# Graph attention layer over edges, with self loops and a residual

A Trainium2 kernel in raw Bass, and a series of changes to it. Each change is traced through the code, then its result is given.

The kernel runs in three phases, `prologue`, `edge_loop` and `finale`, and orders its engines by hand with semaphores. The prologue takes mean and variance of each node row, applies the normalisation with a Relu, projects the rows into `xl_table` and `xr_parts`, and builds the tables for the edge walk. The edge loop gathers rows of `xl_table`, forms attention logits, and keeps per-node sums, running maxima, edge counts and radial sums in `acc`. The finale handles the 49 windows of nodes in `FBATCH` = 7 batches of `FB` = 7: `means` derives the mean edge attribute and the old maximum, the self-loop logit is formed and rescaled against that maximum, and the projected result is added to `x`. There the Vector, Scalar and Tensor queues each run `for b in range(-1, FBATCH)` with `n = b + 1`, so the front of batch `n` overlaps the back of batch `b`.

## The inputs

The reference program's inputs, by name, type and shape:

~~~text
x: float32 [6250, 256]
src: int32 [206250]
dst: int32 [206250]
edge_attr_32: float32 [206250, 32]
L0_gnn_W_n2m: float32 [128, 256]
L0_gnn_W_r2m: float32 [128, 32]
L0_gnn_Wl: float32 [128, 128]
L0_gnn_bl: float32 [128]
L0_gnn_Wr: float32 [128, 128]
L0_gnn_br: float32 [128]
L0_gnn_We: float32 [128, 128]
L0_gnn_att: float32 [8, 16]
L0_gnn_bias: float32 [128]
L0_gnn_W_m2n: float32 [256, 128]
~~~

## The kernel

This version passes the check below. Parts that the changes do not touch are left out, as marked.

~~~python
from contextlib import ExitStack
import numpy as np
import concourse.bass as bass
from concourse import mybir
FP32, BF16, I32 = mybir.dt.float32, mybir.dt.bfloat16, mybir.dt.int32
ALU, ACT, AX = mybir.AluOpType, mybir.ActivationFunctionType, mybir.AxisListType
P = 128
N, D_NODE, D_MSG, D_RBF, HEADS = 6250, 256, 128, 32, 8
D_HEAD = D_MSG // HEADS
E = 206250
TILES = 4
GROUP = TILES * P
SPLIT = 2
PIECE = GROUP // SPLIT
PT = TILES // SPLIT
PIECES = -(-E // PIECE)
OVERLAP = PIECES * PIECE - E
WINDOWS = -(-N // P)
LAST_ROWS = N - (WINDOWS - 1) * P
STEPS = -(-(PIECES + WINDOWS - 1) // SPLIT)
PARTS = 3
HC = D_HEAD + 2
MSG = HEADS * HC
CNT = MSG + 1
AGG = CNT + D_RBF
BIG = 2.0 ** 100
FAR = -2.0 ** 99
NO_NODE = 1 << 20
NO_ROW = WINDOWS * P
EPS = 1e-5
SLOPE = 0.2
RING = 24
SRING = 8
MRING = 3
UNROLL = 48
BATCH = 8
BATCHES = -(-STEPS // BATCH)
MASK_ROWS = BATCHES * BATCH
WALK = SPLIT * MASK_ROWS
META_ROWS = WALK - (WINDOWS - 1)
CHUNKS = -(-MASK_ROWS // P)
LAG = BATCH + 9
ROWS = BATCH * HEADS
SEQ = 2 * SPLIT * BATCH + 1
MASK = PIECE + 1
FIRST = MASK
LAST = FIRST + PIECE
MASKS = LAST + PIECE + 3
XCHUNKS = 6
WRING = 4
FB = 7
FBATCH = WINDOWS // FB
assert FB * FBATCH == WINDOWS
def sweep(eng, start, lo, hi, end, ring, unroll):
    rounds = (hi - lo) // unroll
    for k in range(start, lo):
        yield k, k % ring, k // ring
    with eng.Fori(0, rounds) as b:
        for i in range(lo, lo + unroll):
            yield b * unroll + i, i % ring, b * (unroll // ring) + i // ring
    for k in range(lo + rounds * unroll, end):
        yield k, k % ring, k // ring
def inside(j, count):
    return not isinstance(j, int) or 0 <= j < count
def one(k):
    return slice(k, k + 1) if isinstance(k, int) else bass.DynSlice(k, 1)
def entries(nc, engine, tab, k, top):
    at_k = slice(SPLIT * k, SPLIT * k + SPLIT) if isinstance(k, int) else bass.DynSlice(SPLIT * k, SPLIT)
    _, values = nc.values_load_multi_w_load_instructions(
        tab[0:1, at_k], engines=[engine], min_val=0, max_val=top,
        skip_runtime_bounds_check_because="the prologue counts the walk's windows and edges within these bounds")
    return values
def parts_of(parts, w, i):
    return parts[:, one(w), i].rearrange("p a d -> p (a d)")
def settled(eng, value):
    return value if isinstance(value, int) else eng.snap(eng.to_reg(value))
def high(words):
    return words.bitcast(BF16).rearrange("p (c two) -> p c two", two=2)[:, :, 1]
def at(tile, w):
    if isinstance(w, int):
        return tile[:, w]
    return tile[:, bass.DynSlice(w, 1), :].rearrange("p a d -> p (a d)")
def gat_kernel(nc, x, src, dst, edge_attr, W_n2m, W_r2m, Wl, bl, Wr, br, We, att, bias, W_m2n, out):
    xl_table = nc.dram_tensor("xl_table", (WINDOWS * P + 1, D_MSG), FP32, kind="Internal").ap()
    meta_dram = nc.dram_tensor("meta_dram", (META_ROWS, 3, PIECE), I32, kind="Internal").ap()
    slot_dram = nc.dram_tensor("slot_dram", (MASK_ROWS, GROUP), BF16, kind="Internal").ap()
    masks_dram = nc.dram_tensor("masks_dram", (WALK, MASKS), BF16, kind="Internal").ap()
    with ExitStack() as ctx:
        def sb(name, shape, dt=FP32):
            return ctx.enter_context(nc.sbuf_tensor(name, shape, dt))
# ... lines 91 to 106 left out
        banks = ctx.enter_context(nc.psum_tensor("banks", [P, 8, 512], FP32))
# ... lines 108 to 116 left out
def prologue(nc, banks, xl_table, meta_dram, slot_dram, masks_dram, inputs,
# ... lines 118 to 124 left out
    with ExitStack() as ctx:
        def sb(name, shape, dt=FP32):
            return ctx.enter_context(nc.sbuf_tensor(name, shape, dt))
        def sem(name):
            return ctx.enter_context(nc.semaphore(name))
# ... lines 130 to 172 left out
        mv = sb("mv", [P, WINDOWS, 2])
        var_eps = sb("var_eps", [P, WINDOWS])
        std = sb("std", [P, WINDOWS])
        rstd = sb("rstd", [P, WINDOWS])
        shift = sb("shift", [P, WINDOWS])
        h = sb("h", [P, 2, D_NODE])
        hT = sb("hT", [P, 2, D_NODE])
        x_in = [sem(f"x_in{i}") for i in range(XCHUNKS + 1)]
        masks_out = [sem(f"masks_out{i}") for i in (0, 1)]
        meta_out, far_out, slots_out, halo_in = map(sem, ("meta_out", "far_out", "slots_out", "halo_in"))
        lr_out = [sem(f"lr_out{i}") for i in range(WRING)]
        weights_in, lasts_in = map(sem, ("weights_in", "lasts_in"))
        rows_in = [sem(f"rows_in{i}") for i in (0, 1)]
        ones_ready, ident_zero, ident_ready, iotas_int, iotas_ready, pads_ready, x_tail_zero, far_ready = map(
            sem, ("ones_ready", "ident_zero", "ident_ready", "iotas_int", "iotas_ready", "pads_ready",
                  "x_tail_zero", "far_ready"))
        ident16_ready, wT_done, wT_ready, w_prod, w_copied = map(
            sem, ("ident16_ready", "wT_done", "wT_ready", "w_prod", "w_copied"))
        ends_set, runs_ready, starts_ready, firsts_ready, masks_ready = map(
            sem, ("ends_set", "runs_ready", "starts_ready", "firsts_ready", "masks_ready"))
        halo_set, head_set, pad_set, att_placed, w2_set, w2_ready = map(
            sem, ("halo_set", "head_set", "pad_set", "att_placed", "w2_set", "w2_ready"))
        lasts_ready, lasts_spread, counted, clipped, first_ready, begun_ready, walk_spread, walk_done, \
            tabs_ready = map(sem, ("lasts_ready", "lasts_spread", "counted", "clipped", "first_ready",
                                   "begun_ready", "walk_spread", "walk_done", "tabs_ready"))
        col_set, col_ready, base_ready, piece_ready, keys_ready, conv_ready, slots_ready, tab_done, tab_copied = map(
            sem, ("col_set", "col_ready", "base_ready", "piece_ready", "keys_ready", "conv_ready", "slots_ready",
                  "tab_done", "tab_copied"))
        bn_done, mv_done, var_done, std_done, rstd_done, shift_done = map(
            sem, ("bn_done", "mv_done", "var_done", "std_done", "rstd_done", "shift_done"))
        h_ready, hT_done, hT_ready, proj_done, lr_ready, hi_ready, rest_ready, mid_ready, lo_ready = map(
            sem, ("h_ready", "hT_done", "hT_ready", "proj_done", "lr_ready", "hi_ready", "rest_ready", "mid_ready",
                  "lo_ready"))
        ctx.callback(nc.all_engine_barrier, sems_to_clear=range(x_in[0].num, lo_ready.num + 1))
        block = ctx.enter_context(nc.Block())
        hT_ps, proj_ps = [banks[:, i] for i in (0, 1)], [banks[:, i] for i in (2, 3)]
        wps, cps = [banks[:, i] for i in (4, 5)], [banks[:, i] for i in (6, 7)]
        col_ps = banks[:, 7, WALK // 2:WALK // 2 + CHUNKS * SPLIT]
        tab_ps = [banks[:, i].rearrange("p (t r) -> p t r", t=TILES) for i in range(4)]
        n_weights = 5 + TILES + 5
        n_meta = 10
        chunk_rows = [min(P, MASK_ROWS - c * P) for c in range(CHUNKS)]
        col_parts = ((slice(0, P), slice(0, (CHUNKS - 1) * SPLIT)),
                     (slice(0, chunk_rows[-1]), slice((CHUNKS - 1) * SPLIT, CHUNKS * SPLIT)))
        @block.sync
        def _(sp):
            xw = x[0:full_w * P, :].rearrange("(w p) d -> p w d", p=P)
            for c in range(XCHUNKS):
                sp.dma_start(x_sb[:, c * xc:(c + 1) * xc, :], xw[:, c * xc:(c + 1) * xc, :]).then_inc(x_in[c], 16)
            sp.wait_ge(x_tail_zero, 1)
            sp.dma_start(x_sb[0:LAST_ROWS, full_w, :], x[full_w * P:N, :]).then_inc(x_in[XCHUNKS], 16)
            sp.wait_ge(halo_set, 2)
            sp.wait_ge(keys_ready, CHUNKS * SPLIT)
            r, c = chunk_rows[-1], CHUNKS - 1
            for to, of, there, here in ((0, GROUP, 0, 1), (GROUP + 1, 1, 1, 0)):
                for n, chunks in ((P, slice(0, c)), (r, slice(c, CHUNKS))):
                    sp.dma_start(keys[here:n - there, chunks, to:to + 1], keys[there:n - here, chunks, of:of + 1],
                                 allow_slow_non_contiguous=True).then_inc(halo_in, 16)
            sp.dma_start(keys[0:1, 1:CHUNKS, 0:1], keys[P - 1:P, 0:c, GROUP:GROUP + 1],
                         allow_slow_non_contiguous=True).then_inc(halo_in, 16)
            sp.dma_start(keys[P - 1:P, 0:c, GROUP + 1:], keys[0:1, 1:CHUNKS, 1:2],
# ... lines 234 to 246 left out
            for i in (0, 1):
                sp.wait_ge(masks_out[i], 16 * (CHUNKS // 2))
            sp.wait_ge(far_out, 16)
            sp.wait_ge(slots_out, 16 * CHUNKS)
            sp.wait_ge(meta_out, 16 * n_meta)
            for s in range(WRING):
                sp.wait_ge(lr_out[s], 16 * (-(-(WINDOWS - s) // WRING)))
        @block.gpsimd
        def _(pool):
# ... lines 256 to 278 left out
            pool.wait_ge(ident_ready, 1)
            nc.gpsimd.tensor_copy(ident16[:], ident[:]).then_inc(ident16_ready, 1)
            pool.wait_ge(piece_ready, 2)
            pool.wait_ge(meta_out, 16 * n_meta)
            for c, r in enumerate(chunk_rows):
# ... lines 284 to 286 left out
                for q in range(SPLIT):
                    i = c * SPLIT + q
                    pool.indirect_dma_start(out=rows[0:r, c % 2, q].rearrange("p i e -> p (i e)"), out_offset=None,
                                            in_=meta_dram.rearrange("g i e -> g (i e)"),
                                            in_offset=bass.IndirectOffsetOnAxis(ap=piece_col[0:r, i:i + 1], axis=0)
                                            ).then_inc(rows_in[c % 2], 16)
            for w, s, r in sweep(pool, 0, WRING, WINDOWS - 2, WINDOWS + 1, WRING, WRING):
                if inside(w, WINDOWS):
# ... lines 295 to 300 left out
        def _(act):
# ... lines 302 to 338 left out
            for w, s, _ in sweep(act, -2, WRING, WINDOWS - 2, WINDOWS, WRING, WRING):
                if inside(w + 2, WINDOWS):
                    if inside(w, WINDOWS):
                        act.wait_ge(hT_done, w + 1)
                    nc.scalar.activation(h[:, s % 2], at(x_sb, w + 2), ACT.Relu, bias=shift[:, one(w + 2)],
                                         scale=rstd[:, one(w + 2)]).then_inc(h_ready, 1)
                if inside(w + 1, WINDOWS):
                    act.wait_ge(hT_done, w + 2)
# ... lines 347 to 351 left out
        def _(pe):
# ... lines 353 to 370 left out
            for i in range(3):
                nc.tensor.transpose(wps[0][:, i * P:(i + 1) * P], Wlre[:, i], ident[:]).then_inc(wT_done, 1)
            for i in range(2):
                nc.tensor.transpose(wps[1][:, i * P:(i + 1) * P], Wout[:, i], ident[:]).then_inc(wT_done, 1)
            pe.wait_ge(wT_ready, 2)
            for c in range(2):
                for i in range(2):
                    nc.tensor.matmul(wps[0][:, (2 * c + i) * P:(2 * c + i + 1) * P], W1[:, c * P:(c + 1) * P],
                                     WlreT[:, i], start=True, stop=True).then_inc(w_prod, 1)
            nc.tensor.matmul(wps[1][:, 0:D_MSG], Wr2m[:].rearrange("p t k -> p (t k)"), WlreT[:, 2],
                             start=True, stop=True).then_inc(w_prod, 1)
            nc.tensor.matmul(wps[1][:, D_MSG:2 * D_MSG], ones[0:1, :], att_row[:], start=True, stop=True
                             ).then_inc(w_prod, 1)
            nc.tensor.matmul(wps[1][:, 2 * D_MSG:4 * D_MSG], ones[0:1, :], lr_row[:], start=True, stop=True
                             ).then_inc(w_prod, 1)
            for c, r in enumerate(chunk_rows):
                pe.wait_ge(conv_ready, (c + 1) * (SPLIT + 1))
# ... lines 388 to 394 left out
                mm.then_inc(tab_done, 1)
            pe.wait_ge(w_copied, 4)
            w_of = Wall[:].rearrange("p b r -> p (b r)")
            pe.wait_ge(tab_copied, 2 * CHUNKS)
            for w, s, _ in sweep(pe, -1, WRING, WINDOWS - 2, WINDOWS, WRING, WRING):
                if inside(w + 1, WINDOWS):
# ... lines 401 to 415 left out
        def _(dve):
            early = (XCHUNKS - 1) * xc
            def stats(windows):
                for w in windows:
                    if w % xc == 0:
                        dve.wait_ge(x_in[w // xc], 16)
                    nc.vector.bn_stats(bn[:, w], x_sb[:, w]).then_inc(bn_done, 1)
                    if w:
                        dve.wait_ge(bn_done, w)
                        nc.vector.bn_aggr(mv[:, w - 1], bn[:, w - 1]).then_inc(mv_done, 1)
# ... lines 426 to 453 left out
            dve.wait_ge(col_ready, 2)
            nc.vector.tensor_tensor(piece_col[:], entry_col[:], win_col[:], ALU.subtract).then_inc(piece_ready, 2)
            nc.vector.tensor_scalar(plus_base[:], win_col[:], float(P), None, ALU.mult).then_inc(base_ready, 1)
            nc.vector.tensor_scalar(minus_base[:], win_col[:], -float(P), None, ALU.mult).then_inc(base_ready, 1)
# ... lines 458 to 461 left out
            nc.vector.tensor_copy(win_tab[:], walk[0:1, 0]).then_inc(tabs_ready, 1)
            nc.vector.tensor_tensor(walk[0:1, 1], iota_s[0:1, :], walk[0:1, 0], ALU.subtract).then_inc(walk_done, 1)
            dve.wait_ge(walk_done, 3)
            nc.vector.tensor_scalar(edge_tab[:], walk[0:1, 1], float(PIECE), float(E - PIECE), ALU.mult, ALU.min
                                    ).then_inc(tabs_ready, 1)
            stats(range(early))
            dve.wait_ge(wT_done, 5)
            nc.vector.tensor_copy(WlreT[:].rearrange("p i d -> p (i d)"), wps[0][:, 0:3 * P]).then_inc(wT_ready, 1)
            nc.vector.tensor_copy(W_outT[:], wps[1][:, 0:2 * P]).then_inc(wT_ready, 1)
            dve.wait_ge(base_ready, 2)
            for c, r in enumerate(chunk_rows):
                dve.wait_ge(rows_in[c % 2], 16 * SPLIT * (c // 2 + 1))
                if c >= 2:
                    dve.wait_ge(tab_done, c - 1)
# ... lines 476 to 483 left out
            def masks_of(to, of, n):
# ... lines 485 to 489 left out
                dve.wait_ge(runs_ready, n)
                nc.vector.tensor_scalar(start, start, -BIG, None, ALU.mult).then_inc(starts_ready, 1)
                dve.wait_ge(starts_ready, n)
                inner, back = start[:, 1:PIECE], start[:, PIECE - 1:0:-1]
# ... lines 494 to 511 left out
            nc.vector.scalar_tensor_tensor(out=shift[:], in0=mv[:, :, 0], scalar=-1.0, in1=rstd[:],
                                           op0=ALU.mult, op1=ALU.mult).then_inc(shift_done, 1)
            dve.wait_ge(w_prod, 7)
            nc.vector.tensor_copy(Wall[:].rearrange("p b d -> p (b d)"), wps[0]).then_inc(w_copied, 1)
            nc.vector.tensor_copy(Wc[:], wps[1][:, 0:D_MSG]).then_inc(w_copied, 1)
            nc.vector.tensor_copy(att_bc[:], wps[1][:, D_MSG:2 * D_MSG]).then_inc(w_copied, 1)
            nc.vector.tensor_copy(lr_bias[:], wps[1][:, 2 * D_MSG:4 * D_MSG]).then_inc(w_copied, 1)
            dve.wait_ge(w_copied, 4)
            nc.vector.memset(Wc2[:], 0.0).then_inc(w2_set, 1)
            dve.wait_ge(w2_set, 1)
# ... lines 522 to 531 left out
            for w, s, r in sweep(dve, 0, WRING, WINDOWS - 2, WINDOWS + 2, WRING, WRING):
# ... lines 533 to 539 left out
                if inside(w - 1, WINDOWS):
                    dve.wait_ge(hi_ready, w)
                    nc.vector.tensor_tensor(rest[:, (s - 1) % WRING], lr_sb[:, (s - 1) % WRING, D_MSG:],
                                            parts_of(xr_parts, w - 1, 0), ALU.subtract).then_inc(rest_ready, 1)
                if inside(w - 2, WINDOWS):
                    dve.wait_ge(mid_ready, w - 1)
                    nc.vector.tensor_tensor(parts_of(xr_parts, w - 2, 2), rest[:, (s - 2) % WRING],
                                            parts_of(xr_parts, w - 2, 1), ALU.subtract).then_inc(lo_ready, 1)
def edge_loop(nc, banks, xl_table, slot_dram, masks_dram, edge_attr,
              xr_parts, ident, ident16, ones, iota_n, node_of, att_pad, Wc2, minus_slot, src_tab, win_tab, edge_tab,
              acc):
    with ExitStack() as ctx:
        def sb(name, shape, dt=FP32):
            return ctx.enter_context(nc.sbuf_tensor(name, shape, dt))
        def sem(name):
            return ctx.enter_context(nc.semaphore(name))
# ... lines 556 to 592 left out
        FULL, GATHERED = SPLIT * 16, TILES * 16
# ... lines 594 to 603 left out
        SET_UP, ACC_PARTS = 4, 7
        TICK, Z = 3, 5
        first, last_turn = -2, STEPS + LAG + 1
        looped = (4 * BATCH - 1, STEPS - 2)
        FORTH, BACK, ENDS, CHAIN, SPREAD, RAISE, TURN, SCALE, RESCALE = 1, 2, 3, 4, 5, 6, 7, 8, 9
        def batch_at(s, r, piece):
            return None if (s - piece) % BATCH else r * (UNROLL // BATCH) + (s - piece) // BATCH - 1
        def has(b):
            return b is not None and inside(b, BATCHES)
        def by_head(row):
            return row.rearrange("o (d q) -> o d q", d=HEADS)
        def places(row):
            return by_head(row)[:, :, 1:SEQ].rearrange("o d (k e) -> o d k e", e=2)
        @block.sync
        def _(sp):
            for k, s, r in sweep(sp, 0, 4 * BATCH, STEPS, MASK_ROWS, UNROLL, UNROLL):
# ... lines 620 to 633 left out
                for h in range(SPLIT):
                    at_row = h * ROWS + s % BATCH * HEADS
                    sp.dma_start(masks[at_row:at_row + HEADS, at_m],
                                 masks_dram[one(SPLIT * k + h)].broadcast_to([HEADS, MASKS])).then_inc(masks_in[at_m], 16)
        @block.gpsimd
        def _(pool):
            for k in range(STEPS):
                if k >= RING:
                    pool.wait_ge(msg_ready, TICK * (k - RING + 1))
                for t in range(TILES):
                    e = TILES * k + t
                    pool.indirect_dma_start(out=xl_g[:, k % RING, t], out_offset=None, in_=xl_table,
                                            in_offset=bass.IndirectOffsetOnAxis(ap=src_tab[:, e:e + 1], axis=0)
                                            ).then_inc(gathers[k % RING], 16)
        @block.tensor
        def _(pe):
            pe.wait_ge(set_up, SET_UP)
            for k, s, r in sweep(pe, first, *looped, last_turn, UNROLL, UNROLL):
# ... lines 652 to 728 left out
                if has(b):
# ... lines 730 to 733 left out
                    for i in range(PT):
                        nc.tensor.transpose(turned[:, 0, i], low[:, i::PT], ident[:])
                        mm = nc.tensor.transpose(turned[:, 1, i], last_max[:, i::PT], ident[:])
                    mm.then_inc(wT_done, 1)
                    pe.wait_ge(shrink_ready, b + 1)
                    nc.tensor.matmul(factor_ps, ones[0:1, :], shrink[:], start=True, stop=True).then_inc(spread_done, 1)
        @block.scalar
        def _(act):
            for k, s, r in sweep(act, first, *looped, last_turn, UNROLL, UNROLL):
# ... lines 743 to 768 left out
                if inside(k, STEPS):
                    for h in range(SPLIT):
                        act.wait_ge(z_done, Z * k + (2, Z)[h])
                        if inside(k - 1, STEPS):
                            act.wait_ge(u_ready, Z * (k - 1) + (2, Z)[h])
                        nc.scalar.activation(relu[:, h], z_ps[h], ACT.Relu, scale=1.0 - SLOPE).then_inc(relu_ready, 2 + h)
                if inside(k + 1, STEPS):
                    act.wait_ge(rbfT_done, k + 2)
# ... lines 777 to 794 left out
        def _(dve):
            nc.vector.memset(msg[:, :, :, MSG:CNT], 1.0).then_inc(set_up, 1)
            nc.vector.memset(seq_max[:], -BIG).then_inc(set_up, 1)
            nc.vector.memset(seq_cut[:], -BIG).then_inc(set_up, 1)
            nc.vector.memset(seq_in[:], -BIG).then_inc(set_up, 1)
            dve.wait_ge(set_up, SET_UP)
            for k, s, r in sweep(dve, first, *looped, last_turn, UNROLL, UNROLL):
# ... lines 802 to 841 left out
                if inside(k - LAG + 1, STEPS):
                    row = slice(m % BATCH * HEADS, (m % BATCH + 1) * HEADS)
                    if m % BATCH == 0:
                        b = r * (UNROLL // BATCH) + (s - LAG + 1) // BATCH
                        dve.wait_ge(wT_done, b + 1)
                    if inside(k - LAG - 1, STEPS):
                        dve.wait_ge(agg_done, TICK * (k - LAG))
# ... lines 849 to 871 left out
                if has(b):
                    at_m = ((s - BACK) // BATCH - 1) % MRING
                    dve.wait_ge(forth_done, b + 1)
                    nc.vector.tensor_tensor_scan(run_max[:, ::-1], masks[:, at_m, PIECE:0:-1], forth[:, ::-1], -BIG,
                                                 ALU.add, ALU.max).then_inc(run_done, 1)
                b = batch_at(s, r, CHAIN)
                if has(b):
# ... lines 879 to 882 left out
                    nc.vector.tensor_tensor_scan(seq_forth[:], seq_cut[:, 0:HEADS * SEQ], seq_in[:], -BIG, ALU.add,
                                                 ALU.max).then_inc(seq_half, 1)
                    dve.wait_ge(seq_half, b + 1)
                    nc.vector.tensor_tensor_scan(seq_max[:, par, ::-1], seq_cut[:, HEADS * SEQ:0:-1],
                                                 seq_forth[:, ::-1], -BIG, ALU.add, ALU.max).then_inc(seq_done, 1)
                    dve.wait_ge(seq_done, b + 1)
                    for e in (0, 1):
# ... lines 890 to 895 left out
                if has(b):
# ... lines 897 to 905 left out
                    dve.wait_ge(run_ready, b + 1)
                    nc.vector.tensor_tensor(low[:], LT_ps[par], run_max[:], ALU.subtract).then_inc(below_ready, 1)
                    nc.vector.scalar_tensor_tensor(out=last_max[:], in0=masks[:, at_m, 1:MASK], scalar=-1.0 / BIG,
                                                   in1=run_max[:], op0=ALU.mult, op1=ALU.mult).then_inc(last_ready, 1)
                b = batch_at(s, r, RESCALE)
                if has(b) and inside(b - 1, BATCHES):
                    dve.wait_ge(factor_ready, b + 1)
                    dve.wait_ge(added, TICK * (a + 1))
                    last = acc[:, one(w_sum[SPLIT - 1]), 0:MSG].rearrange("p a (h c) -> p (a h) c", c=HC)
                    nc.vector.tensor_tensor(last, last, factor[:].unsqueeze(2).broadcast_to([P, HEADS, HC]), ALU.mult
                                            ).then_inc(rescaled, 1)
def finale(nc, banks, x, xl_table, xr_parts, ident, ident16, att_bc, Wc, W_outT, bias_col, acc, out):
    with ExitStack() as ctx:
        def sb(name, shape, dt=FP32):
            return ctx.enter_context(nc.sbuf_tensor(name, shape, dt))
        def sem(name):
            return ctx.enter_context(nc.semaphore(name))
        x_in = sb("x_in", [P, 2, FB, D_NODE])
        xl_in = sb("xl_in", [P, 2, FB, D_MSG])
        deg = sb("deg", [P, FB])
        inv_deg = sb("inv_deg", [P, FB])
        mean = sb("mean", [P, FB, D_RBF])
        meanT = sb("meanT", [P, FB, P])
        missing = sb("missing", [P, FB])
        node_max = sb("node_max", [P, FB, HEADS])
        z = sb("z_loop", [P, FB, D_MSG])
        relu_z = sb("relu_z", [P, FB, D_MSG])
        u = sb("u_loop", [P, FB, D_MSG])
        u_att = sb("u_att_loop", [P, FB, D_MSG])
        loop_logit = sb("loop_logit", [P, FB, HEADS])
        top = sb("top", [P, FB, HEADS])
        falls = sb("falls", [P, 2, FB, HEADS])
        weights = sb("weights", [P, 2, FB, HEADS])
        total_old = sb("total_old", [P, FB, HEADS])
        total = sb("total", [P, FB, HEADS])
        inv_total = sb("inv_total", [P, FB, HEADS])
        shares = sb("shares", [P, 2, FB, HEADS])
# ... lines 943 to 945 left out
        result = sb("result", [P, 2, FB, D_NODE])
        (deg_done, missing_done, inv_done, node_max_done, mean_done, meanT_done, meanT_ready, z_done, z_added, relu_done,
         u_done, att_done, logit_done, top_done, falls_done, weights_done, told_done, total_done, itotal_done,
         shares_done, old_done, own_done, gatT_done, gatT_ready, y_done, result_ready, tail_loaded, meanT_zero) = map(sem, (
# ... lines 950 to 961 left out
        def _(sp):
            def rows(table, b, n=FB):
                return table[b * (FB * P):b * (FB * P) + n * P, :].rearrange("(w p) d -> p w d", p=P)
            def load_x(b):
                whole = FB if b < FBATCH - 1 else FB - 1
                sp.dma_start(x_in[:, b % 2, 0:whole], rows(x, b, whole)).then_inc(x_loaded[b % 2], 16)
                if b == FBATCH - 1:
                    sp.dma_start(x_in[0:LAST_ROWS, b % 2, FB - 1], x[N - LAST_ROWS:N, :]).then_inc(tail_loaded, 16)
# ... lines 970 to 982 left out
            sp.dma_start(out[N - LAST_ROWS:N, :], result[0:LAST_ROWS, (FBATCH - 1) % 2, FB - 1]
                         ).then_inc(written[(FBATCH - 1) % 2], 16)
            for i in (0, 1):
                sp.wait_ge(written[i], 16 * (len(range(i, FBATCH, 2)) + (i == (FBATCH - 1) % 2)))
        @block.gpsimd
        def _(pool):
            nc.gpsimd.memset(meanT[:], 0.0).then_inc(meanT_zero, 1)
        @block.tensor
        def _(pe):
            for b in range(-1, FBATCH):
                n = b + 1
                if n < FBATCH:
# ... lines 995 to 1000 left out
                    if n:
                        pe.wait_ge(z_added, n)
                    for lo, hi in halves:
                        for part in range(PARTS):
# ... lines 1005 to 1010 left out
                if b >= 0:
                    pe.wait_ge(old_done, b + 1)
                    pe.wait_ge(own_done, b + 1)
                    pe.wait_ge(meanT_ready, min(n + 1, FBATCH))
                    for i in range(FB):
                        nc.tensor.matmul(T_ps[:, i], old[:, b % 2, i], ident[:], start=True, stop=False)
# ... lines 1017 to 1022 left out
                        for i in range(lo, hi):
                            mm = nc.tensor.matmul(y_ps[:, i], gatT[:, i], W_outT[:], start=True, stop=True)
                        mm.then_inc(y_done, 1)
        @block.scalar
        def _(act):
            for b in range(-1, FBATCH):
                n = b + 1
                if n < FBATCH:
                    act.wait_ge(meanT_done, n + 1)
                    if n == 0:
                        act.wait_ge(meanT_zero, 1)
                    nc.scalar.activation(meanT[0:D_RBF], T_ps[0:D_RBF, 0:FB], ACT.Copy).then_inc(meanT_ready, 1)
                if b >= 0:
                    act.wait_ge(gatT_done, b + 1)
                    if b:
                        act.wait_ge(y_done, 2 * b)
                    nc.scalar.activation(gatT[:], T_ps[:, 0:FB], ACT.Identity, bias=bias_col[:]).then_inc(gatT_ready, 1)
                if n < FBATCH:
                    act.wait_ge(z_added, n + 1)
                    if n:
                        act.wait_ge(u_done, n)
                    nc.scalar.activation(relu_z[:], z[:], ACT.Relu, scale=1.0 - SLOPE).then_inc(relu_done, 1)
                if n < FBATCH:
                    act.wait_ge(falls_done, 2 * n + 2)
                    nc.scalar.activation(weights[:], falls[:], ACT.Exp).then_inc(weights_done, 1)
        @block.vector
        def _(dve):
            def heads(ap):
                return ap.rearrange("p w (h d) -> p w h d", h=HEADS)
            def spread(ap):
                return ap.unsqueeze(3).broadcast_to([P, FB, HEADS, D_HEAD])
            def of(b):
                return acc[:, b * FB:(b + 1) * FB]
            def sums_of(b):
                return of(b)[:, :, 0:MSG].rearrange("p w (h c) -> p w h c", c=HC)
            def means(n):
                if n:
                    dve.wait_ge(meanT_done, n)
                nc.vector.tensor_scalar(deg[:], of(n)[:, :, MSG], 1.0, None, ALU.max).then_inc(deg_done, 1)
                nc.vector.tensor_scalar(missing[:], of(n)[:, :, MSG], 1.0, -1.0, ALU.min, ALU.add
                                        ).then_inc(missing_done, 1)
                dve.wait_ge(deg_done, n + 1)
                nc.vector.reciprocal(inv_deg[:], deg[:]).then_inc(inv_done, 1)
                dve.wait_ge(inv_done, n + 1)
                nc.vector.tensor_tensor(mean[:], of(n)[:, :, CNT:AGG],
                                        inv_deg[:].unsqueeze(2).broadcast_to([P, FB, D_RBF]), ALU.mult
                                        ).then_inc(mean_done, 1)
                dve.wait_ge(missing_done, n + 1)
                nc.vector.scalar_tensor_tensor(
                    out=node_max[:], in0=missing[:].unsqueeze(2).broadcast_to([P, FB, HEADS]), scalar=BIG,
                    in1=sums_of(n)[:, :, :, HC - 1], op0=ALU.mult, op1=ALU.add).then_inc(node_max_done, 1)
            def results(b):
                for half, (lo, hi) in enumerate(halves):
                    dve.wait_ge(y_done, 2 * b + half + 1)
                    if half == 0:
                        dve.wait_ge(x_loaded[b % 2], (b // 2 + 1) * 16)
                        if b >= 2:
                            dve.wait_ge(written[b % 2], (b // 2) * 16)
                    if half and b == FBATCH - 1:
                        dve.wait_ge(tail_loaded, 16)
                    nc.vector.tensor_tensor(result[:, b % 2, lo:hi], y_ps[:, lo:hi], x_in[:, b % 2, lo:hi], ALU.add
                                            ).then_inc(result_ready, 1)
            for b in range(-1, FBATCH):
                n = b + 1
                if n < FBATCH:
                    means(n)
                if b >= 0:
                    dve.wait_ge(weights_done, b + 1)
                    nc.vector.tensor_tensor(total_old[:], sums_of(b)[:, :, :, D_HEAD], weights[:, 0], ALU.mult
                                            ).then_inc(told_done, 1)
                    dve.wait_ge(told_done, b + 1)
                    nc.vector.tensor_tensor(total[:], total_old[:], weights[:, 1], ALU.add).then_inc(total_done, 1)
                    dve.wait_ge(total_done, b + 1)
                    nc.vector.reciprocal(inv_total[:], total[:]).then_inc(itotal_done, 1)
                    dve.wait_ge(itotal_done, b + 1)
                    nc.vector.tensor_tensor(shares[:], weights[:],
                                            inv_total[:].unsqueeze(1).broadcast_to([P, 2, FB, HEADS]), ALU.mult
                                            ).then_inc(shares_done, 1)
                    dve.wait_ge(shares_done, b + 1)
                    if b >= 2:
                        dve.wait_ge(gatT_done, b - 1)
                    nc.vector.tensor_tensor(heads(old[:, b % 2]), sums_of(b)[:, :, :, 0:D_HEAD], spread(shares[:, 0]),
                                            ALU.mult).then_inc(old_done, 1)
                    dve.wait_ge(xl_loaded[b % 2], (b // 2 + 1) * 16)
                    nc.vector.tensor_tensor(heads(own[:, b % 2]), heads(xl_in[:, b % 2]), spread(shares[:, 1]),
                                            ALU.mult).then_inc(own_done, 1)
                if n < FBATCH:
                    dve.wait_ge(z_done, n + 1)
                    dve.wait_ge(xl_loaded[n % 2], (n // 2 + 1) * 16)
                    if n:
                        dve.wait_ge(u_done, n)
                    nc.vector.tensor_tensor(z[:], z_ps[:, 0:FB], xl_in[:, n % 2], ALU.add).then_inc(z_added, 1)
                if b >= 1:
                    results(b - 1)
                if n < FBATCH:
                    dve.wait_ge(relu_done, n + 1)
                    nc.vector.scalar_tensor_tensor(out=u[:], in0=z[:], scalar=SLOPE, in1=relu_z[:],
                                                   op0=ALU.mult, op1=ALU.add).then_inc(u_done, 1)
                    dve.wait_ge(u_done, n + 1)
                    nc.vector.tensor_tensor(u_att[:], u[:], att_bc[:].unsqueeze(1).broadcast_to([P, FB, D_MSG]),
                                            ALU.mult).then_inc(att_done, 1)
                    dve.wait_ge(att_done, n + 1)
                    nc.vector.tensor_reduce(loop_logit[:], heads(u_att[:]), AX.X, ALU.add).then_inc(logit_done, 1)
                    dve.wait_ge(logit_done, n + 1)
                    dve.wait_ge(node_max_done, n + 1)
                    nc.vector.tensor_tensor(top[:], loop_logit[:], node_max[:], ALU.max).then_inc(top_done, 1)
                    dve.wait_ge(top_done, n + 1)
                    nc.vector.tensor_tensor(falls[:, 0], node_max[:], top[:], ALU.subtract
                                            ).then_inc(falls_done, 1)
                    nc.vector.tensor_tensor(falls[:, 1], loop_logit[:], top[:], ALU.subtract).then_inc(falls_done, 1)
            results(FBATCH - 1)
_INS = ["x", "src", "dst", "edge_attr_32"] + ["L0_gnn_" + n for n in (
    "W_n2m", "W_r2m", "Wl", "bl", "Wr", "br", "We", "att", "bias", "W_m2n")]
def kernel(**inputs):
    import concourse.bacc as bacc
    from concourse.bass_utils import run_bass_kernel_spmd as run
    nc = bacc.Bacc("TRN2", target_bir_lowering=False, num_devices=1)
    arrays, args = {}, []
    for name in _INS:
        a = np.ascontiguousarray(inputs[name])
        arrays[f"in_{name}"] = a
        args.append(nc.dram_tensor(f"in_{name}", a.shape, mybir.dt.from_np(a.dtype), kind="ExternalInput").ap())
    args.append(nc.dram_tensor("out_0", (N, D_NODE), FP32, kind="ExternalOutput").ap())
    gat_kernel(nc, *args)
    return run(nc, [arrays], core_ids=[0]).results[0]["out_0"]
~~~

## The check

Each version is built for the chip and then run in the instruction-level simulator with its race detector on. The run must end, and the outputs must be finite and agree with the reference within bounds. A version can fail by a data race (a PSUM bank conflict among them), a semaphore race, a deadlock, NaN or inf, wrong values, a read of memory that it has not written, or a refusal by the build. The simulator fills memory that was never written with NaN and refuses most reads of bytes that still belong to an earlier tile.

## Change 1, to the kernel above

~~~diff
--- before.py
+++ after.py
@@ -927,7 +927,7 @@
         mean = sb("mean", [P, FB, D_RBF])
         meanT = sb("meanT", [P, FB, P])
         missing = sb("missing", [P, FB])
-        node_max = sb("node_max", [P, FB, HEADS])
+        node_max = sb("node_max", [P, 2, FB, HEADS])
         z = sb("z_loop", [P, FB, D_MSG])
         relu_z = sb("relu_z", [P, FB, D_MSG])
         u = sb("u_loop", [P, FB, D_MSG])
@@ -1032,16 +1032,16 @@
                     if n == 0:
                         act.wait_ge(meanT_zero, 1)
                     nc.scalar.activation(meanT[0:D_RBF], T_ps[0:D_RBF, 0:FB], ACT.Copy).then_inc(meanT_ready, 1)
+                if n < FBATCH:
+                    act.wait_ge(z_added, n + 1)
+                    if n:
+                        act.wait_ge(u_done, n)
+                    nc.scalar.activation(relu_z[:], z[:], ACT.Relu, scale=1.0 - SLOPE).then_inc(relu_done, 1)
                 if b >= 0:
                     act.wait_ge(gatT_done, b + 1)
                     if b:
                         act.wait_ge(y_done, 2 * b)
                     nc.scalar.activation(gatT[:], T_ps[:, 0:FB], ACT.Identity, bias=bias_col[:]).then_inc(gatT_ready, 1)
-                if n < FBATCH:
-                    act.wait_ge(z_added, n + 1)
-                    if n:
-                        act.wait_ge(u_done, n)
-                    nc.scalar.activation(relu_z[:], z[:], ACT.Relu, scale=1.0 - SLOPE).then_inc(relu_done, 1)
                 if n < FBATCH:
                     act.wait_ge(falls_done, 2 * n + 2)
                     nc.scalar.activation(weights[:], falls[:], ACT.Exp).then_inc(weights_done, 1)
@@ -1069,7 +1069,7 @@
                                         ).then_inc(mean_done, 1)
                 dve.wait_ge(missing_done, n + 1)
                 nc.vector.scalar_tensor_tensor(
-                    out=node_max[:], in0=missing[:].unsqueeze(2).broadcast_to([P, FB, HEADS]), scalar=BIG,
+                    out=node_max[:, n % 2], in0=missing[:].unsqueeze(2).broadcast_to([P, FB, HEADS]), scalar=BIG,
                     in1=sums_of(n)[:, :, :, HC - 1], op0=ALU.mult, op1=ALU.add).then_inc(node_max_done, 1)
             def results(b):
                 for half, (lo, hi) in enumerate(halves):
@@ -1082,10 +1082,9 @@
                         dve.wait_ge(tail_loaded, 16)
                     nc.vector.tensor_tensor(result[:, b % 2, lo:hi], y_ps[:, lo:hi], x_in[:, b % 2, lo:hi], ALU.add
                                             ).then_inc(result_ready, 1)
+            means(0)
             for b in range(-1, FBATCH):
                 n = b + 1
-                if n < FBATCH:
-                    means(n)
                 if b >= 0:
                     dve.wait_ge(weights_done, b + 1)
                     nc.vector.tensor_tensor(total_old[:], sums_of(b)[:, :, :, D_HEAD], weights[:, 0], ALU.mult
@@ -1112,6 +1111,8 @@
                     if n:
                         dve.wait_ge(u_done, n)
                     nc.vector.tensor_tensor(z[:], z_ps[:, 0:FB], xl_in[:, n % 2], ALU.add).then_inc(z_added, 1)
+                if n + 1 < FBATCH:
+                    means(n + 1)
                 if b >= 1:
                     results(b - 1)
                 if n < FBATCH:
@@ -1125,9 +1126,9 @@
                     nc.vector.tensor_reduce(loop_logit[:], heads(u_att[:]), AX.X, ALU.add).then_inc(logit_done, 1)
                     dve.wait_ge(logit_done, n + 1)
                     dve.wait_ge(node_max_done, n + 1)
-                    nc.vector.tensor_tensor(top[:], loop_logit[:], node_max[:], ALU.max).then_inc(top_done, 1)
+                    nc.vector.tensor_tensor(top[:], loop_logit[:], node_max[:, n % 2], ALU.max).then_inc(top_done, 1)
                     dve.wait_ge(top_done, n + 1)
-                    nc.vector.tensor_tensor(falls[:, 0], node_max[:], top[:], ALU.subtract
+                    nc.vector.tensor_tensor(falls[:, 0], node_max[:, n % 2], top[:], ALU.subtract
                                             ).then_inc(falls_done, 1)
                     nc.vector.tensor_tensor(falls[:, 1], loop_logit[:], top[:], ALU.subtract).then_inc(falls_done, 1)
             results(FBATCH - 1)
~~~

The change gives `node_max` two halves, calls `means(n + 1)` right after `z` is written, and moves the `relu_z` activation ahead of `gatT`. Two things are to be checked: whether each read of `missing` by the `node_max` instruction is known complete before the next `means` call rewrites it, and whether the new order of waits on `z_added`, `gatT_done` and `meanT_done` is free of a cycle.

`means(n)` writes `deg`, `missing`, `inv_deg` and `mean` in turn, and the `scalar_tensor_tensor` that writes `node_max[:, n % 2]` comes last. That last instruction reads `missing` and counts on `node_max_done`. `means(1)` is now called right after the first `z`, and opens with `dve.wait_ge(meanT_done, n)` at 1.

`meanT_done` reports the Tensor engine's use of `mean`, which is issued ahead of the `node_max` instruction, so it says nothing about that one. The wait `dve.wait_ge(node_max_done, n + 1)` stands before `top`, behind `means(1)` in the queue. The rewrite of `missing` for batch 1 is therefore not ordered after its read for batch 0. The Trainium skill's page "VectorE: DVE Perf Modes" reports that one Vector instruction in between removed even the stale read after a write that it measured; with the `z` addition and the new `deg` in between, a chip is unlikely to be harmed. The race detector's rule is broken.

The waits form no cycle: `z_added` for `n` comes ahead of `means(n + 1)`, and `gatT` for `b` waits on Tensor work behind `old_done` and `own_done`, which Vector issues before `z`, and behind `meanT_ready`, which Scalar issues first in its iteration, and on `y_done` of the previous batch.

Verdict: it fails with a data race.

Result: the version failed with a data race.

~~~text
RaceCondition: Single-core race (core 0)
WRITE(missing) without proper synchronization with prior op READ(missing) which is DVE instruction #4165, but this WRITE is only synchronized with DVE instructions through #4164.
Prior Instruction I-26325 : DVE TensorScalarPtr wait:S[missing_done]>=1 out=[dt.float32@node_max_set:[[112, 128], [1, 56]]] in=[dt.float32@missing_set:[[7, 128], [1, 7], [0, 8]], 1267650600228229400000000000000, dt.float32@acc_set+17:[[8673, 128], [177, 7], [18, 8]]] op0=AluOpType.mult reverse0=False op1=AluOpType.add reverse1=False apply_transpose=False is_tensor_scalar_addr=False is_scalar_tensor_tensor=True is_tensor_tensor_scan=False negate_second_output=False  update:S[node_max_done]++1
[cut]
~~~

## Change 2, to the kernel above

~~~diff
--- before.py
+++ after.py
@@ -927,7 +927,7 @@
         mean = sb("mean", [P, FB, D_RBF])
         meanT = sb("meanT", [P, FB, P])
         missing = sb("missing", [P, FB])
-        node_max = sb("node_max", [P, FB, HEADS])
+        node_max = sb("node_max", [P, 2, FB, HEADS])
         z = sb("z_loop", [P, FB, D_MSG])
         relu_z = sb("relu_z", [P, FB, D_MSG])
         u = sb("u_loop", [P, FB, D_MSG])
@@ -1032,16 +1032,16 @@
                     if n == 0:
                         act.wait_ge(meanT_zero, 1)
                     nc.scalar.activation(meanT[0:D_RBF], T_ps[0:D_RBF, 0:FB], ACT.Copy).then_inc(meanT_ready, 1)
+                if n < FBATCH:
+                    act.wait_ge(z_added, n + 1)
+                    if n:
+                        act.wait_ge(u_done, n)
+                    nc.scalar.activation(relu_z[:], z[:], ACT.Relu, scale=1.0 - SLOPE).then_inc(relu_done, 1)
                 if b >= 0:
                     act.wait_ge(gatT_done, b + 1)
                     if b:
                         act.wait_ge(y_done, 2 * b)
                     nc.scalar.activation(gatT[:], T_ps[:, 0:FB], ACT.Identity, bias=bias_col[:]).then_inc(gatT_ready, 1)
-                if n < FBATCH:
-                    act.wait_ge(z_added, n + 1)
-                    if n:
-                        act.wait_ge(u_done, n)
-                    nc.scalar.activation(relu_z[:], z[:], ACT.Relu, scale=1.0 - SLOPE).then_inc(relu_done, 1)
                 if n < FBATCH:
                     act.wait_ge(falls_done, 2 * n + 2)
                     nc.scalar.activation(weights[:], falls[:], ACT.Exp).then_inc(weights_done, 1)
@@ -1058,6 +1058,7 @@
             def means(n):
                 if n:
                     dve.wait_ge(meanT_done, n)
+                    dve.wait_ge(node_max_done, n)
                 nc.vector.tensor_scalar(deg[:], of(n)[:, :, MSG], 1.0, None, ALU.max).then_inc(deg_done, 1)
                 nc.vector.tensor_scalar(missing[:], of(n)[:, :, MSG], 1.0, -1.0, ALU.min, ALU.add
                                         ).then_inc(missing_done, 1)
@@ -1069,7 +1070,7 @@
                                         ).then_inc(mean_done, 1)
                 dve.wait_ge(missing_done, n + 1)
                 nc.vector.scalar_tensor_tensor(
-                    out=node_max[:], in0=missing[:].unsqueeze(2).broadcast_to([P, FB, HEADS]), scalar=BIG,
+                    out=node_max[:, n % 2], in0=missing[:].unsqueeze(2).broadcast_to([P, FB, HEADS]), scalar=BIG,
                     in1=sums_of(n)[:, :, :, HC - 1], op0=ALU.mult, op1=ALU.add).then_inc(node_max_done, 1)
             def results(b):
                 for half, (lo, hi) in enumerate(halves):
@@ -1082,10 +1083,9 @@
                         dve.wait_ge(tail_loaded, 16)
                     nc.vector.tensor_tensor(result[:, b % 2, lo:hi], y_ps[:, lo:hi], x_in[:, b % 2, lo:hi], ALU.add
                                             ).then_inc(result_ready, 1)
+            means(0)
             for b in range(-1, FBATCH):
                 n = b + 1
-                if n < FBATCH:
-                    means(n)
                 if b >= 0:
                     dve.wait_ge(weights_done, b + 1)
                     nc.vector.tensor_tensor(total_old[:], sums_of(b)[:, :, :, D_HEAD], weights[:, 0], ALU.mult
@@ -1112,6 +1112,8 @@
                     if n:
                         dve.wait_ge(u_done, n)
                     nc.vector.tensor_tensor(z[:], z_ps[:, 0:FB], xl_in[:, n % 2], ALU.add).then_inc(z_added, 1)
+                if n + 1 < FBATCH:
+                    means(n + 1)
                 if b >= 1:
                     results(b - 1)
                 if n < FBATCH:
@@ -1125,9 +1127,9 @@
                     nc.vector.tensor_reduce(loop_logit[:], heads(u_att[:]), AX.X, ALU.add).then_inc(logit_done, 1)
                     dve.wait_ge(logit_done, n + 1)
                     dve.wait_ge(node_max_done, n + 1)
-                    nc.vector.tensor_tensor(top[:], loop_logit[:], node_max[:], ALU.max).then_inc(top_done, 1)
+                    nc.vector.tensor_tensor(top[:], loop_logit[:], node_max[:, n % 2], ALU.max).then_inc(top_done, 1)
                     dve.wait_ge(top_done, n + 1)
-                    nc.vector.tensor_tensor(falls[:, 0], node_max[:], top[:], ALU.subtract
+                    nc.vector.tensor_tensor(falls[:, 0], node_max[:, n % 2], top[:], ALU.subtract
                                             ).then_inc(falls_done, 1)
                     nc.vector.tensor_tensor(falls[:, 1], loop_logit[:], top[:], ALU.subtract).then_inc(falls_done, 1)
             results(FBATCH - 1)
~~~

The change gives `node_max` two halves, calls `means` one batch ahead with an added wait on `node_max_done`, and moves `relu_z` ahead of `gatT`. Two things are to be checked: whether the waits order every rewrite of `missing` and of a `node_max` half after its last read, and whether the Vector, Scalar and Tensor queues can always advance under the new order.

`missing` is read by the `scalar_tensor_tensor` that counts on `node_max_done`, once per call of `means`. Calls run `means(0)`, then `means(1)` to `means(6)`, one each, so `dve.wait_ge(node_max_done, n)` stands for n finished reads before `missing` is written again. `means(n + 1)` writes half `(n + 1) % 2`, last read by `top` and `falls[:, 0]` of batch n - 1. Those feed `falls_done`, two per batch; Scalar waits `2 * n + 2` before `weights`, and Vector has waited `weights_done, b + 1`, that is n, earlier in the iteration. Both buffers are rewritten after their last read.

On Scalar, `meanT` is copied first and needs `meanT_done`, fed by the `mean` issued one iteration earlier. `relu_z` waits for `z_added` at n + 1, issued before `means(n + 1)`, and for the previous batch's `u_done`. `gatT` for b waits on Tensor work fed by `old` and `own`, issued before `z`. `results(b - 1)` needs `y_done` at 2b, fed by the previous iteration's `gatT`. Each of these waits looks back to work already issued, so all three queues advance.

Verdict: it passes the check.

Result: the version passed the check.

## Change 3, to the kernel above

~~~diff
--- before.py
+++ after.py
@@ -1032,16 +1032,16 @@
                     if n == 0:
                         act.wait_ge(meanT_zero, 1)
                     nc.scalar.activation(meanT[0:D_RBF], T_ps[0:D_RBF, 0:FB], ACT.Copy).then_inc(meanT_ready, 1)
+                if n < FBATCH:
+                    act.wait_ge(z_added, n + 1)
+                    if n:
+                        act.wait_ge(u_done, n)
+                    nc.scalar.activation(relu_z[:], z[:], ACT.Relu, scale=1.0 - SLOPE).then_inc(relu_done, 1)
                 if b >= 0:
                     act.wait_ge(gatT_done, b + 1)
                     if b:
                         act.wait_ge(y_done, 2 * b)
                     nc.scalar.activation(gatT[:], T_ps[:, 0:FB], ACT.Identity, bias=bias_col[:]).then_inc(gatT_ready, 1)
-                if n < FBATCH:
-                    act.wait_ge(z_added, n + 1)
-                    if n:
-                        act.wait_ge(u_done, n)
-                    nc.scalar.activation(relu_z[:], z[:], ACT.Relu, scale=1.0 - SLOPE).then_inc(relu_done, 1)
                 if n < FBATCH:
                     act.wait_ge(falls_done, 2 * n + 2)
                     nc.scalar.activation(weights[:], falls[:], ACT.Exp).then_inc(weights_done, 1)
@@ -1058,6 +1058,7 @@
             def means(n):
                 if n:
                     dve.wait_ge(meanT_done, n)
+                    dve.wait_ge(node_max_done, n)
                 nc.vector.tensor_scalar(deg[:], of(n)[:, :, MSG], 1.0, None, ALU.max).then_inc(deg_done, 1)
                 nc.vector.tensor_scalar(missing[:], of(n)[:, :, MSG], 1.0, -1.0, ALU.min, ALU.add
                                         ).then_inc(missing_done, 1)
~~~

The change moves the `relu_z` activation ahead of the `gatT` activation on the Scalar engine and adds a wait on `node_max_done` at the start of `means` for `n` above zero. Two things are to be checked: whether `z_added` can reach `n + 1` without the `gatT` activation now behind it, and whether `node_max_done` reaches `n` through instructions issued before that wait.

`z_added` at n + 1 comes from Vector's `tensor_tensor` into `z`, behind waits on `z_done`, `xl_loaded` and `u_done`. The Tensor engine makes `z` in the front half of its iteration, ahead of the block under `if b >= 0:` whose matmuls into `T_ps` feed `gatT` for b. Scalar supplies `meanT` first in its own iteration. `weights_done` at b + 1 and `u_done` at n belong to the previous iteration. None of these needs `gatT` for b. In turn `gatT` waits for work behind `old_done` and `own_done`, issued before `z`, and for `y_done` at 2b, the previous batch. `relu_z` can therefore go first, and it touches only `z` and `relu_z`.

`means` is still called once per n at the top of the loop, and each call's `scalar_tensor_tensor` adds one to `node_max_done`. Before `means(n)` the calls 0 to n - 1 have been issued on this queue, giving n increments. The wait before `top` in the previous iteration already asked for n, so the added wait is always met.

Verdict: it passes the check.

Result: the version passed the check.
